# A change to a kernel

A Trainium2 kernel in raw Bass. Each change is traced through the code before it is run; then its result is given, and at the end why.

## The kernel

This version passes the check below. Parts that the changes do not touch are left out, as marked.

~~~python
import concourse.bass as bass
from concourse import mybir
from contextlib import ExitStack, contextmanager
def gps_layer_program(nc, x, row, col, weight, gnn_wT, gnn_b, qkv_wT, ln1_g, ln1_b, mix_w1T, mix_b1,
                      mix_w2T, mix_b2, ln2_g, ln2_b, router_w, router_b, exp_w1, exp_b1, exp_w2, exp_b2,
                      ffn_g, ffn_b, out, xg_dram):
    f32, bf16, i32, u32 = mybir.dt.float32, mybir.dt.bfloat16, mybir.dt.int32, mybir.dt.uint32
    f32r = mybir.dt.float32r
    ALU, ACT, AX = mybir.AluOpType, mybir.ActivationFunctionType, mybir.AxisListType
    P = 128
    N, C = out.shape
    TILES = x.shape[0] // P
    PAIRS = TILES // 2
    LAST = N - (TILES - 1) * P
    H, HD = 8, C // 8
    HH = H // 2
    CC = C // P
# ... lines 18 to 21 left out
    CAPACITY = float(-(-N * 5 // (4 * NE)))
    EK = row.shape[1]
    GC = 13
# ... lines 25 to 30 stand in the diff
    ROUNDS = 2 * PAIRS
    COLS = -(-(EK + TILES - 1) // HAND) * HAND
    TAIL = COLS // HAND - ROUNDS * HANDS
    assert TAIL == 2 and COLS <= 512
    VE = P + HH
    NH = TOPK * FJ
    BLK = 2 * P
# ... lines 38 to 42 left out
    with ctx:
        def sb(name, shape, dt=f32):
            return scope.enter_context(nc.sbuf_tensor(name, shape, dt))
        def sem(name):
            return ctx.enter_context(nc.semaphore(name))
        scope = ctx
        X = sb("X", [P, TILES * C])
        XN = sb("XN", [P, TILES * C])
        XS = sb("XS", [P, 2, C])
        ST = sb("ST", [P, TILES * 6])
        MV = sb("MV", [P, TILES, 2])
        SD = sb("SD", [P, TILES])
        RS = sb("RS", [P, TILES])
        NM = sb("NM", [P, TILES])
        ROWC = sb("ROWC", [P, 5, C])
        B2R, L2G, L2B, FG, FB = (ROWC[:, n, :] for n in range(5))
        carrier = sb("carrier", [P, 1])
        eps_ln = sb("eps_ln", [P, 1])
        ident = sb("ident", [P, P])
        iota = sb("iota", [P, P])
# ... lines 63 to 70 stand in the diff
        mhalf = sb("mhalf", [P, 1])
        scope = ctx.enter_context(ExitStack())
        until_ffn = scope
        XT = sb("XT", [P, CC, 2, P])
        XGS = sb("XGS", [P, 2, 2, C])
        QKVW = sb("QKVW", [P, CC, 3 * C])
        GW = sb("GW", [P, CC, C])
# ... lines 78 to 84 left out
        local_p = sb("local_p", [P, 1])
        local_i = sb("local_i", [P, 1], i32)
        hmask = sb("hmask", [P, VE])
# ... lines 88 to 92 left out
        BID = sb("BID", [1, ROUNDS + 1, -(-RC // 4) * 4], i32)
        VX = sb("VX", [P, 2, CC, VE])
        scope = ctx.enter_context(ExitStack())
        EROW = sb("EROW", [P, EK], i32)
        ECOL = sb("ECOL", [P, EK], i32)
        EW = sb("EW", [P, EK])
        EBI = sb("EBI", [P, EK], i32)
        EBF = sb("EBF", [P, EK], bf16)
        ELO = sb("ELO", [P, EK], i32)
        EPCI = sb("EPCI", [P, EK], i32)
        EPC = sb("EPC", [P, EK])
        SLOT = sb("SLOT", [P, EK])
        SLOTI = EBI
        TMPI = sb("TMPI", [P, EK], i32)
        LANE = sb("LANE", [P, EK])
        LCOL = sb("LCOL", [P, EK])
        JMAP = sb("JMAP", [P, NG])
# ... lines 110 to 135 stand in the diff
        CB = sb("CB", [P, TILES])
        CBD = sb("CBD", [P, TILES])
        CBP = sb("CBP", [P, 1])
        CMP = sb("CMP", [P, COLS])
# ... lines 140 to 202 left out
        W2H = sb("W2H", [P, NH, C], f32r)
        W2L = sb("W2L", [P, NH, C], f32r)
# ... lines 205 to 211 stand in the diff
        iota_ready = sem("iota_ready")
        pool_const = sem("pool_const")
        dve_const = sem("dve_const")
        stats_done = sem("stats_done")
# ... lines 216 to 223 stand in the diff
        xg_evac = [sem(f"xg_evac{s}") for s in range(2)]
        xg_out = [sem(f"xg_out{s}") for s in range(2)]
# ... lines 226 to 234 stand in the diff
        bid_sum = sem("bid_sum")
        bid_ready = sem("bid_ready")
# ... lines 237 to 316 left out
        block = ctx.enter_context(nc.Block())
        def tile(t):
# ... lines 319 to 326 stand in the diff
            return next(n for n, (lo, hi) in enumerate(BATCHES) if lo <= t < hi)
        def with_block(b):
            return [t for t in (AHEAD + 2 * b, AHEAD + 2 * b + 1) if t < TILES]
        iota_ps, ew_ps = bank[4][:, 0:P], bank[5][:, 0:EK]
# ... lines 331 to 336 left out
        class Chain:
            def __init__(self, eng, s):
                self.eng, self.s, self.n, self.local = eng, s, 0, 0
            def mark(self, ins):
                ins.then_inc(self.s, 1)
                self.n = self.n + 1
                self.local += 1
            def settle(self):
                self.eng.wait_ge(self.s, self.n)
            def link(self, ins):
                self.mark(ins)
                self.settle()
            @contextmanager
            def loop(self, trips, per, first=0):
                base = self.n
                with self.eng.Fori(first, first + trips) as i:
                    self.n, self.local = i * per + (base - first * per), 0
                    yield i
                    assert self.local == per, (self.local, per)
                self.n = base + trips * per
        @block.sync
        def _(sp):
# ... lines 359 to 366 stand in the diff
            sp.dma_start(W2[:, :, :], mix_w2T.rearrange("(c p) o -> p c o", p=P)).then_inc(w_in, 16)
            sp.dma_start(L1G[:, :], ln1_g).then_inc(w_in, 16)
            sp.dma_start(L1B[:, :], ln1_b).then_inc(w_in, 16)
            for dst, src in ((B2R, mix_b2), (L2G, ln2_g), (L2B, ln2_b),
                             (FG, ffn_g), (FB, ffn_b), (GNB[:, :], gnn_b)):
                sp.dma_start(dst, src.to_broadcast([P, C])).then_inc(w_in, 16)
            sp.dma_start(B1C[:, :], mix_b1).then_inc(w_in, 16)
            sp.dma_start(RW[:, :, :], router_w.rearrange("(c p) o -> p c o", p=P)).then_inc(w_in, 16)
            sp.dma_start(RB[:, :], router_b).then_inc(w_in, 16)
            def store_xg(h, q, n=2):
                for s in range(n):
                    sp.wait_ge(xg_evac[s], 2 * h + (q + 1))
# ... lines 379 to 391 left out
            for e, v in enumerate(chosen):
                sp.dma_start(FW2[:, e * FJ:(e + 1) * FJ, :], exp_w2[bass.ds(v, 1), :, :].rearrange("e (j p) d -> p (e j) d", p=P)).then_inc(down_in, 16)
            for e, v in enumerate(chosen):
                sp.dma_start(FB2[:, e, :], exp_b2[bass.ds(v, 1), :].to_broadcast([P, C])).then_inc(b2_in, 16)
            def store_out(b, s, rows=P):
                sp.wait_ge(yo_ready[s], b + 1)
                sp.dma_start(out[bass.ds((2 * b + s) * P, rows), :], YO[0:rows, s, :]).then_inc(out_done[s], 16)
# ... lines 399 to 402 left out
            for s in range(2):
                sp.wait_ge(out_done[s], 16 * (NBLK + (s == 0)))
        @block.gpsimd
        def _(pool):
            chain = Chain(pool, pool_step)
            chain.mark(pool.iota(iota_i[:, :], pattern=[[1, COLS]], base=0, channel_multiplier=0))
# ... lines 409 to 429 stand in the diff
                                              compare_op=ALU.is_ge, fill=0.0, base=base,
                                              pattern=[[hs, HH], [0, HD]], channel_multiplier=cm))
# ... lines 432 to 454 stand in the diff
                    pool.wait_ge(lh_ready, 4 * i + (s + 1))
                    if not first_of(i):
                        pool.wait_ge(grp_done, 4 * i + (s - 3))
                    pool.tensor_tensor(AS[:, s, :, LC:2 * LC], LH[:, s, :, :], per_chunk(EPC, i, s, LC), ALU.mult).then_inc(ap_ready, 1)
# ... lines 459 to 461 left out
            def gather(c):
                r, at = divmod(c, RC)
# ... lines 464 to 475 left out
            def residuals(t):
                pool.wait_ge(f_tp, t + 1)
                pool.tensor_tensor(XN[:, tile(t)], XN[:, tile(t)], B2C[:, :], ALU.add).then_inc(res_ready, 1)
                pool.tensor_tensor(X[:, tile(t)], X[:, tile(t)], FB, ALU.add).then_inc(res_ready, 1)
# ... lines 480 to 489 left out
            rstd3(TILES - 2, 1)
            rstd3(TILES - 1, 0)
# ... lines 492 to 528 stand in the diff
                if not first_of(i):
                    act.wait_ge(grp_done, 4 * i + (s - 3))
                act.wait_ge(oi_ready[2 - s], i + s // 2)
                for k in range(GC):
                    ins = act.activation(LD[:, k, :], iota[:, :], ACT.Abs, scale=-1.0, bias=LANE[:, bass.ds((4 * i + s) * GC + k, 1)])
                chain.link(ins)
                act.activation(OI[:, s, :, :], LD[:, :, :], ACT.Relu, scale=-1.0, bias=ones[:, 0:1]).then_inc(oi_ready[s], 1)
# ... lines 536 to 588 left out
            def b_normalise(i, slots):
# ... lines 590 to 592 left out
                for s in slots:
                    ins = act.activation(XS[:, s, :], TX[:, s, :], ACT.Identity, bias=NM2[:, s:s + 1],
                                         scale=RS2[:, 0, s:s + 1])
# ... lines 596 to 632 left out
            def ffn_deviation(n):
                lo, hi = BATCHES[n]
                act.wait_ge(f_var, n + 1)
                act.activation(SD[:, lo:hi], MV[:, lo:hi, 1], ACT.Sqrt, bias=eps_ln[:, 0:1]).then_inc(f_sd, 1)
            def ffn_normalise(ts):
                for t in ts:
                    act.wait_ge(f_rstd, batch_of(t) + 1)
                    act.activation(XN[:, tile(t)], X[:, tile(t)], ACT.Identity, bias=NM[:, t:t + 1],
                                   scale=RS[:, t:t + 1]).then_inc(f_xn, 1)
# ... lines 642 to 683 left out
        def _(dve):
# ... lines 685 to 691 left out
            def mean_and_variance(lo=0, hi=TILES):
# ... lines 693 to 695 left out
                chain.mark(V.tensor_tensor(rs, st[:, 1, :], st[:, 4, :], ALU.subtract))
                chain.mark(V.tensor_tensor(nm, st[:, 2, :], st[:, 5, :], ALU.add))
                chain.settle()
                chain.mark(V.tensor_scalar(MV[:, lo:hi, 0], sd, 0.5, None, ALU.mult))
# ... lines 700 to 818 stand in the diff
            chain.mark(V.tensor_scalar(TMPI[:, :], SLOTI[:, :], 7, None, ALU.arith_shift_right))
            chain.mark(V.tensor_scalar(SLOTI[:, :], SLOTI[:, :], P - 1, None, ALU.bitwise_and))
            chain.settle()
# ... lines 822 to 857 left out
            def targets(r, cols=RC):
                _, base = nc.values_load_multi_w_load_instructions(
# ... lines 860 to 864 left out
            def select(t, k):
                at = bass.ds(t * HAND + k, 1)
# ... lines 867 to 869 left out
            def add(base, c):
                pair, half = divmod(c, 2)
# ... lines 872 to 906 left out
            for c in range(CC):
                ins = V.tensor_tensor(KVM[:, c, :], bank[4][:, c * VE:(c + 1) * VE], hmask[:, :], ALU.mult)
# ... lines 909 to 946 left out
            def b_out(i, slots):
# ... lines 948 to 951 left out
                for s in slots:
                    ins = V.scalar_tensor_tensor(out=TN[:, s, :], in0=bank[3 + s][:, 0:C], scalar=MV2[:, 1, s, 0:1],
                                                 in1=L2G, op0=ALU.subtract, op1=ALU.mult)
                ins.then_inc(y_used, 1)
            def b_update(i, slots, r, h, k):
# ... lines 957 to 961 left out
                for s in slots:
                    xt = X[:, tile(2 * i + s)]
                    ins = V.scalar_tensor_tensor(out=xt, in0=TN[:, s, :], scalar=RS2[:, 1, s:s + 1], in1=xt,
# ... lines 965 to 1146 left out
        def _(pe):
            T = nc.tensor
            pe.wait_ge(gw_in, 16)
            pe.wait_ge(pool_const, 1)
            def transpose_tile(into, src):
# ... lines 1152 to 1200 stand in the diff
            def group(i, s):
                pe.wait_ge(as_ready, 4 * i + (s + 1))
# ... lines 1203 to 1208 left out
            def place(i, j):
# ... lines 1210 to 1212 left out
                T.matmul(bank[7][:, 0:COLS], GSP[:, j, :], OJ[:, j, :], start=False, stop=False, skip_group_check=True).then_inc(placed[j], 1)
# ... lines 1214 to 1226 left out
            T.matmul(bank[7][:, 0:COLS], zeros[:, :], iota_c[:, :], start=False, stop=True).then_inc(table_done, 1)
            def hand(r, h, js=range(HAND // 2)):
                t = r * HANDS + h
                for j in js:
# ... lines 1231 to 1236 left out
                    for u in range(2):
                        k = 2 * j + u
                        ins = T.matmul(bank[6 + pair % 2][:, u * C:(u + 1) * C], SEL[:, t % 2, k, :], RING[:, h * HAND + k, :],
                                       start=True, stop=True)
                    ins.then_inc(chunk_mm[pair % 2], 1)
# ... lines 1242 to 1249 stand in the diff
                for s in slots:
                    ins = transpose_tile(bank[0][:, s * C:(s + 1) * C], XN[:, tile(2 * i + s)])
# ... lines 1252 to 1435 left out
    get = lambda n: _np.asarray(inputs[n])
    x = get("x")
    n, c = x.shape
    tiles = -(-n // 128)
# ... lines 1440 to 1442 left out
        flat = _np.zeros(128 * chunks, a.dtype)
# ... lines 1444 to 1473 left out
~~~

## The check

Each version is built for the chip and then run in the instruction-level simulator with its race detector on. The run must end, and the outputs must be finite and agree with the reference within bounds. A version can fail by a data race, a semaphore race, a deadlock, NaN or inf, wrong values, a read of memory that it has not written, or a refusal by the build. The simulator fills memory that was never written with NaN and refuses most reads of bytes that still belong to an earlier tile. The race detector takes semaphore waits and drains, with what follows from them, as order. Queue order serves between TensorE's matmuls and transposes, except in the row-tile case below; on another engine it does not order a compute instruction's write after an earlier compute instruction's read, whatever the distance. It also counts as data races, when nothing orders them, two engines on one PSUM bank and 32-partition quadrant, reads included; two matmuls from different row tiles of one tiling mode into one bank and quadrant; and two Pool instructions in which different Q7 cores both read or both write the same 16 partitions, the cores being counted from each operand's start partition. A wait on an engine's compute instruction covers its earlier compute instructions. Most reads of SBUF or PSUM bytes last written under another tensor's name are refused, padding included.

## Change 1, to the kernel above

~~~diff
--- before.py
+++ after.py
@@ -25,6 +25,11 @@
     NG = EK // GC
     LC = 64
     assert NG * GC == EK and NG % 4 == 0 and TILES + GC + (TILES * (P - 1)) // P <= LC
+    GS = 4
+    SETS = NG // GS
+    CH = GS * GC
+    QS4, CQ = SETS // 2, 2 * CH
+    assert CQ <= P and CH <= P // 2 and QS4 * TILES <= 512 and 2 * SETS * TILES + TILES <= 512 and NG // 2 * TILES <= 512
     HAND = 6
     HANDS = 3
     RC = HANDS * HAND
@@ -63,8 +68,7 @@
         iota_c = sb("iota_c", [P, COLS])
         ones = sb("ones", [P, P])
         onesb = sb("onesb", [P, P], bf16)
-        from_here = sb("from_here", [P, P], bf16)
-        row0 = sb("row0", [P, P], bf16)
+        before_me = sb("before_me", [P, P], bf16)
         zeros = sb("zeros", [P, P])
         RW = sb("RW", [P, CC, NE])
         RB = sb("RB", [1, NE])
@@ -110,26 +114,30 @@
         JPAIR = sb("JPAIR", [P, NG // 2])
         sort_scope = scope
         scope = ctx.enter_context(ExitStack())
-        RESTART = sb("RESTART", [P, EK], bf16)
         OH = sb("OH", [P, TILES, EK], bf16)
-        SC = sb("SC", [P, TILES, EK], bf16)
-        NT = TILES * NG
-        CNT = sb("CNT", [P, TILES, NG])
-        Q1 = sb("Q1", [P, TILES, NG])
-        Q0 = sb("Q0", [P, TILES, NG])
-        RSB = sb("RSB", [P, TILES, NG])
-        Q1I = sb("Q1I", [P, TILES, NG], i32)
-        Q0I = sb("Q0I", [P, TILES, NG], i32)
-        QLI = sb("QLI", [P, TILES, NG], i32)
-        F0, F1 = Q0, Q1
-        TCH = sb("TCH", [P, NG, TILES])
-        LINC = sb("LINC", [P, NG, TILES])
-        LOFF = sb("LOFF", [P, NG, TILES])
-        RSG = sb("RSG", [P, NG, TILES])
-        TAB0 = sb("TAB0", [P, NG, TILES], bf16)
-        TAB1 = sb("TAB1", [P, NG, TILES], bf16)
-        DC = sb("DC", [P, NG, TILES])
-        DD = LINC
+        CNT = sb("CNT", [P, QS4, TILES], bf16)
+        TRI = sb("TRI", [P, 6, P], bf16)
+        PLACE = sb("PLACE", [P, GS, GC])
+        MKF = sb("MKF", [P, GC])
+        MK = sb("MK", [P, GC], bf16)
+        J1 = sb("J1", [P, GS])
+        SELJ = sb("SELJ", [P, GS, P], bf16)
+        RS8 = sb("RS8", [P, SETS, TILES])
+        F01I = sb("F01I", [P, 2, SETS, TILES], i32)
+        F01 = sb("F01", [P, 2, SETS, TILES])
+        TCH = sb("TCH", [P, SETS, TILES])
+        LINC = sb("LINC", [P, SETS, TILES])
+        LOFF = sb("LOFF", [P, SETS, TILES])
+        LREL = sb("LREL", [P, SETS, TILES])
+        S0 = sb("S0", [P, SETS, TILES])
+        S0I = sb("S0I", [P, SETS, TILES], i32)
+        TP = sb("TP", [P, SETS, TILES], bf16)
+        MT = sb("MT", [P, SETS, TILES, GC], bf16)
+        DC = sb("DC", [P, SETS, TILES])
+        DD = sb("DD", [P, SETS, TILES])
+        EE = sb("EE", [P, 2, SETS, GS, TILES])
+        LB = sb("LB", [P, NG, TILES])
+        DCB = sb("DCB", [P, NG, TILES])
         NBI = sb("NBI", [P, TILES], i32)
         NBF = sb("NBF", [P, TILES])
         CBI = sb("CBI", [P, TILES])
@@ -205,7 +213,7 @@
         HFH = [HFH0, sb("HFH1", [P, NH, BLK], f32r)]
         HFL = [HFL0, sb("HFL1", [P, NH, BLK], f32r)]
         bank = [ctx.enter_context(nc.psum_tensor(f"bank{n}", [P, 512], f32)) for n in range(8)]
-        x_in = sem("x_in")
+        x_in = [sem(f"x_in{n}") for n in range(2)]
         w_in = sem("w_in")
         gw_in = sem("gw_in")
         e_in = sem("e_in")
@@ -216,8 +224,7 @@
         aggr_done = sem("aggr_done")
         std_ready = sem("std_ready")
         rstd_ready = sem("rstd_ready")
-        xs_ready = [sem(f"xs_ready{s}") for s in range(2)]
-        xn_kept = [sem(f"xn_kept{s}") for s in range(2)]
+        xn_ready = sem("xn_ready")
         tp_done = [sem(f"tp_done{s}") for s in range(2)]
         xt_ready = [sem(f"xt_ready{s}") for s in range(2)]
         g_done = [sem(f"g_done{s}") for s in range(2)]
@@ -226,9 +233,18 @@
         dve_step = sem("dve_step")
         act_step = sem("act_step")
         pool_step = sem("pool_step")
+        oh_made = sem("oh_made")
         counted = sem("counted")
-        totals_done = sem("totals_done")
-        tables_ready = sem("tables_ready")
+        cnt_ready = sem("cnt_ready")
+        prefix_done = sem("prefix_done")
+        tp_ready = sem("tp_ready")
+        m_ready = sem("m_ready")
+        dd_ready = sem("dd_ready")
+        ee_ready = sem("ee_ready")
+        el_done = sem("el_done")
+        lb_ready = sem("lb_ready")
+        ed_done = sem("ed_done")
+        ed_read = sem("ed_read")
         rank_done = [sem(f"rank_done{s}") for s in range(2)]
         rank_read = [sem(f"rank_read{s}") for s in range(2)]
         bid_cmp = sem("bid_cmp")
@@ -319,8 +335,11 @@
             return bass.ds(t * C, C)
         def toks(t, n=P):
             return bass.ds(t * P, n)
+        X_PARTS = ((0, TILES // 2), (TILES // 2, TILES))
         BATCHES = ((0, 6), (6, 14), (14, 22), (22, TILES))
         AHEAD = 8
+        EL_AFTER, LB_AFTER, ED_AFTER, COLUMNS_AT, BID_AFTER, BID_AT = 7, 9, 11, 9, 17, 13
+        RANKS_PER_TILE = (2, 3)
         def turned_tile(t):
             return bank[t if t < 4 else 6 + t % 2][:, 0:C]
         def batch_of(t):
@@ -359,8 +378,9 @@
             sp.dma_start(EROW[:, :], row).then_inc(e_in, 16)
             sp.dma_start(ECOL[:, :], col).then_inc(e_in, 16)
             sp.dma_start(EW[:, :], weight).then_inc(e_in, 16)
-            sp.dma_start(X[:, :].rearrange("p (t c) -> p t c", c=C),
-                         x.rearrange("(t p) c -> p t c", p=P)).then_inc(x_in, 16)
+            for n, (lo, hi) in enumerate(X_PARTS):
+                sp.dma_start(X[:, lo * C:hi * C].rearrange("p (t c) -> p t c", c=C),
+                             x[lo * P:hi * P, :].rearrange("(t p) c -> p t c", p=P)).then_inc(x_in[n], 16)
             sp.dma_start(GW[:, :, :], gnn_wT.rearrange("(c p) o -> p c o", p=P)).then_inc(gw_in, 16)
             sp.dma_start(QKVW[:, :, :], qkv_wT.rearrange("(c p) o -> p c o", p=P)).then_inc(w_in, 16)
             sp.dma_start(W1[:, :, :], mix_w1T.rearrange("(c p) o -> p c o", p=P)).then_inc(w_in, 16)
@@ -409,21 +429,18 @@
             chain.mark(pool.iota(local_i[:, :], pattern=[[0, 1]], base=0, channel_multiplier=1))
             chain.settle()
             pool.tensor_copy(iota[:, :], iota_i[:, 0:P]).then_inc(iota_ready, 1)
-            for m in (ident, ones, zeros, onesb, from_here, row0, hmask):
-                chain.mark(pool.memset(m[:, :], {"ident": 0.0, "zeros": 0.0, "from_here": -1.0}.get(m.name, 1.0)))
-            chain.mark(pool.memset(RESTART[:, :], 1.0))
-            chain.mark(pool.memset(RSB[:, :, :], 1.0))
-            chain.mark(pool.memset(RSG[:, :, :], 1.0))
+            for m in (ident, ones, zeros, onesb, before_me, hmask):
+                chain.mark(pool.memset(m[:, :], 0.0 if m.name in ("ident", "zeros") else 1.0))
+            chain.mark(pool.memset(TRI[:, :, :], 1.0))
+            chain.mark(pool.memset(RS8[:, :, :], 1.0))
             chain.mark(pool.memset(eps_ln[:, :], EPS_LN))
             chain.mark(pool.memset(mhalf[:, :], -0.5))
             chain.mark(pool.memset(VX[:, :, :, :], 1.0))
             chain.settle()
             chain.mark(pool.affine_select(out=ident[:, :], in_=ident[:, :], compare_op=ALU.not_equal, fill=1.0,
                                           base=0, pattern=[[-1, P]], channel_multiplier=1))
-            chain.mark(pool.affine_select(out=from_here[:, :], in_=from_here[:, :], compare_op=ALU.is_ge, fill=0.0,
-                                          base=0, pattern=[[-1, P]], channel_multiplier=1))
-            chain.mark(pool.affine_select(out=row0[:, :], in_=row0[:, :], compare_op=ALU.is_ge, fill=0.0,
-                                          base=0, pattern=[[0, P]], channel_multiplier=-1))
+            chain.mark(pool.affine_select(out=before_me[:, :], in_=before_me[:, :], compare_op=ALU.is_ge, fill=0.0,
+                                          base=-1, pattern=[[1, P]], channel_multiplier=-1))
             for base, cm, hs in ((0, 1, -HD), (HD - 1, -1, HD)):
                 chain.link(pool.affine_select(out=hmask[:, 0:P].rearrange("p (h d) -> p h d", d=HD),
                                               in_=hmask[:, 0:P].rearrange("p (h d) -> p h d", d=HD),
@@ -432,23 +449,35 @@
                 chain.link(pool.affine_select(out=hmask[:, P:VE], in_=hmask[:, P:VE],
                                               compare_op=ALU.is_ge, fill=0.0, base=base,
                                               pattern=[[hs, HH]], channel_multiplier=cm))
-            chain.mark(pool.memset(RESTART[:, :].rearrange("p (g k) -> p g k", k=GC)[:, :, 0:1], 0.0))
-            chain.mark(pool.memset(RSB[:, :, 0:1], 0.0))
-            chain.mark(pool.memset(RSG[:, :, 0:1], 0.0))
+            chain.mark(pool.memset(RS8[:, :, 0:1], 0.0))
+            for h in range(2):
+                halves = TRI[:, h, :].rearrange("p (u c) -> p u c", u=2)
+                chain.mark(pool.affine_select(out=halves, in_=halves, compare_op=ALU.is_ge, fill=0.0,
+                                              base=h * CH - 1, pattern=[[0, 2], [1, P // 2]], channel_multiplier=-1))
+                for kind in range(2):
+                    for u in range(2):
+                        groups = TRI[:, 2 * (kind + 1) + h, u * P // 2:u * P // 2 + CH].rearrange("p (j k) -> p j k", k=GC)
+                        chain.mark(pool.affine_select(out=groups, in_=groups, compare_op=ALU.is_ge, fill=0.0,
+                                                      base=h * CH + kind * GC - 1, pattern=[[GC, GS], [0, GC]],
+                                                      channel_multiplier=-1))
             chain.settle()
             pool.tensor_copy(iota_c[:, :], iota_i[:, :]).then_inc(pool_const, 1)
-            def keep_xn(i, slots):
-                for s in slots:
-                    pool.wait_ge(xs_ready[s], i + 1)
-                    pool.tensor_copy(XN[:, tile(2 * i + s)], XS[:, s, :]).then_inc(xn_kept[s], 1)
-            with pool.Fori(0, PAIRS) as i:
-                keep_xn(i, (0, 1))
-            keep_xn(PAIRS, (0,))
-            for t in range(2):
-                pool.wait_ge(xs_ready[t], PAIRS + (t == 0))
+            def rank_table(n):
+                pool.tensor_tensor(MT[:, n, :, :], TP[:, n, :].rearrange("p (b o) -> p b o", o=1).to_broadcast([P, TILES, GC]),
+                                   MK[:, :].rearrange("p (o k) -> p o k", o=1).to_broadcast([P, TILES, GC]), ALU.mult).then_inc(m_ready, 1)
+            pool.wait_ge(tp_ready, 1)
+            for n in range(SETS):
+                rank_table(n)
+            pool.wait_ge(dd_ready, 1)
+            first_chunk = PLACE[0:P // 2, :, 0:1].rearrange("p (o j) k -> p o j k", o=1).to_broadcast([P // 2, SETS, GS, TILES])
+            for n, m in enumerate((LOFF, DD)):
+                pool.tensor_tensor(EE[0:P // 2, n, :, :, :],
+                                   m[0:P // 2, :, :].rearrange("p s (o b) -> p s o b", o=1).to_broadcast([P // 2, SETS, GS, TILES]),
+                                   first_chunk, ALU.mult).then_inc(ee_ready, 1)
             pool.wait_ge(w_in, WEIGHTS_IN)
             chain.link(pool.tensor_tensor(L2B, L2B, GNB[:, :], ALU.add))
-            with pool.Fori(0, TILES) as t:
+            for t in range(TILES):
+                pool.wait_ge(xn_ready, t + 1)
                 pool.tensor_tensor(X[:, tile(t)], X[:, tile(t)], L2B, ALU.add).then_inc(x_biased, 1)
             def columns_and_rows(i):
                 for s in range(4):
@@ -492,37 +521,41 @@
         @block.scalar
         def _(act):
             act.wait_ge(pool_const, 1)
+            act.activation(SD[0:1, 0:1], eps_ln[0:1, 0:1], ACT.Sqrt)
+            act.wait_ge(counted, 1)
+            act.copy(CNT[0:CQ, :, :], bank[6][0:CQ, 0:QS4 * TILES].rearrange("p (s b) -> p s b", b=TILES)).then_inc(cnt_ready, 1)
             act.wait_ge(aggr_done, 1)
             act.activation(SD[:, :], MV[:, :, 1], ACT.Sqrt, bias=eps_ln[:, 0:1]).then_inc(std_ready, 1)
             act.wait_ge(rstd_ready, 1)
-            def normalise(i, s):
-                act.wait_ge(tp_done[s], i)
-                act.wait_ge(xn_kept[s], i)
-                act.activation(XS[:, s, :], X[:, tile(2 * i + s)], ACT.Identity, bias=NM[:, bass.ds(2 * i + s, 1)],
-                               scale=RS[:, bass.ds(2 * i + s, 1)]).then_inc(xs_ready[s], 1)
-            def xg_evacuate(h, q, s):
-                act.wait_ge(g_done[s], 2 * h + (q + 1))
+            def normalise(t):
+                act.activation(XN[:, tile(t)], X[:, tile(t)], ACT.Identity, bias=NM[:, t:t + 1],
+                               scale=RS[:, t:t + 1]).then_inc(xn_ready, 1)
+            def xg_evacuate(t):
+                h, rest = divmod(t, 4)
+                q, s = divmod(rest, 2)
+                act.wait_ge(g_done[s], t // 2 + 1)
                 act.wait_ge(xg_out[q], h * 16)
                 act.copy(XGS[:, q, s, :], bank[1 + s][:, 0:C]).then_inc(xg_evac[s], 1)
-            def xg_tiles(i, slots, following, before=None):
-                for s in slots:
-                    act.wait_ge(tp_done[s], i + 1)
-                    act.wait_ge(g_done[s], i)
-                    act.copy(XT[:, :, s, :], bank[3 * s][:, 0:C].rearrange("p (c n) -> p c n", n=P)).then_inc(xt_ready[s], 1)
-                    if before:
-                        xg_evacuate(*before, s)
-                    if s in following:
-                        normalise(i + 1, s)
-            normalise(0, 0)
-            normalise(0, 1)
-            xg_tiles(0, (0, 1), (0, 1))
-            with act.Fori(0, PAIRS // 2 - 1) as h:
-                for q in range(2):
-                    xg_tiles(2 * h + (q + 1), (0, 1), (0, 1), before=(h, q))
-            xg_tiles(PAIRS - 1, (0, 1), (0,), before=(PAIRS // 2 - 1, 0))
-            xg_tiles(PAIRS, (0,), (), before=(PAIRS // 2 - 1, 1))
-            xg_evacuate(PAIRS // 2 - 1, 1, 1)
-            xg_evacuate(PAIRS // 2, 0, 0)
+            def xg_tile(t):
+                s = t % 2
+                act.wait_ge(tp_done[s], t // 2 + 1)
+                act.wait_ge(g_done[s], t // 2)
+                act.copy(XT[:, :, s, :], bank[3 * s][:, 0:C].rearrange("p (c n) -> p c n", n=P)).then_inc(xt_ready[s], 1)
+                if t >= 2:
+                    xg_evacuate(t - 2)
+                if t + 2 < TILES:
+                    normalise(t + 2)
+            normalise(0)
+            normalise(1)
+            for t in range(TILES):
+                xg_tile(t)
+                if t == LB_AFTER:
+                    for n in range(2):
+                        act.wait_ge(el_done, n + 1)
+                        act.copy(LB[:, n * NG // 2:(n + 1) * NG // 2, :],
+                                 bank[6 + n][:, 0:NG // 2 * TILES].rearrange("p (g b) -> p g b", b=TILES)).then_inc(lb_ready, 1)
+            xg_evacuate(TILES - 2)
+            xg_evacuate(TILES - 1)
             chain = Chain(act, act_step)
             act.wait_ge(lanes_ready, 1)
             def lanes(i, s):
@@ -700,119 +733,119 @@
                 chain.mark(V.scalar_tensor_tensor(out=rs, in0=rs, scalar=0.25, in1=rs, op0=ALU.mult, op1=ALU.mult))
                 chain.settle()
                 return V.scalar_tensor_tensor(out=MV[:, lo:hi, 1], in0=nm, scalar=1.0 / C, in1=rs, op0=ALU.mult, op1=ALU.add)
-            UN = 5
-            assert TILES % UN == 0
             def tile_statistics(t, done):
                 V.bn_stats(ST[:, bass.ds(t * 6, 6)], X[:, tile(t)]).then_inc(done, 1)
-            def statistics(tiles, done):
-                with dve.Fori(0, tiles // UN) as n:
-                    for m in range(UN):
-                        tile_statistics(n * UN + m, done)
+            dve.wait_ge(iota_ready, 1)
+            chain.link(V.tensor_scalar(local_i[:, :], local_i[:, :], LC - 1, None, ALU.bitwise_and))
+            chain.link(V.tensor_copy(local_p[:, :], local_i[:, :]))
+            chain.link(V.tensor_scalar(PLACE[:, :, :].rearrange("p j k -> p (j k)"), iota[:, 0:CH], local_p[:, 0:1], None, ALU.is_equal))
+            chain.mark(V.tensor_reduce(MKF[:, :], PLACE[:, :, :].rearrange("p j k -> p k j"), AX.X, ALU.add))
+            chain.link(V.tensor_reduce(J1[:, :], PLACE[:, :, :], AX.X, ALU.add))
+            chain.mark(V.tensor_copy(MK[:, :], MKF[:, :]))
+            chain.mark(V.tensor_copy(SELJ[:, :, :], J1[:, :].rearrange("p (j o) -> p j o", o=1).to_broadcast([P, GS, P])))
             dve.wait_ge(e_in, 48)
-            chain.mark(V.tensor_scalar(EBI[:, :], EROW[:, :], 7, None, ALU.arith_shift_right))
-            chain.mark(V.tensor_scalar(ELO[:, :], EROW[:, :], P - 1, None, ALU.bitwise_and))
-            chain.mark(V.tensor_scalar(EPCI[:, :], ECOL[:, :], 7, None, ALU.arith_shift_left))
-            chain.settle()
-            chain.mark(V.tensor_copy(EBF[:, :], EBI[:, :]))
-            chain.link(V.tensor_tensor(TMPI[:, :], EPCI[:, :], ELO[:, :], ALU.bitwise_or))
-            chain.link(V.tensor_copy(EPC[:, :], TMPI[:, :]))
-            dve.wait_ge(iota_ready, 1)
-            with chain.loop(TILES // UN, UN) as n:
-                for m in range(UN):
-                    b = n * UN + m
-                    chain.mark(V.tensor_scalar(OH[:, bass.ds(b, 1), :].rearrange("p a k -> p (a k)"), EBF[:, :],
-                                               iota[:, bass.ds(b, 1)], None, ALU.is_equal))
-            dve.wait_ge(x_in, 16)
-            statistics(TILES, stats_done)
+            chain.link(V.tensor_scalar(EBI[:, :], EROW[:, :], 7, None, ALU.arith_shift_right))
+            chain.link(V.tensor_copy(EBF[:, :], EBI[:, :]))
+            for b in range(TILES):
+                V.tensor_scalar(OH[:, b, :], EBF[:, :], iota[:, b:b + 1], None, ALU.is_equal).then_inc(oh_made, 1)
+            for n, (lo, hi) in enumerate(X_PARTS):
+                dve.wait_ge(x_in[n], 16)
+                for t in range(lo, hi):
+                    tile_statistics(t, stats_done)
             dve.wait_ge(stats_done, TILES)
             mean_and_variance().then_inc(aggr_done, 1)
             chain.settle()
             dve.wait_ge(pool_const, 1)
-            def running_counts(b):
-                V.tensor_tensor_scan(SC[:, bass.ds(b, 1), :].rearrange("p a k -> p (a k)"), RESTART[:, :],
-                                     OH[:, bass.ds(b, 1), :].rearrange("p a k -> p (a k)"), 0.0,
-                                     ALU.mult, ALU.add).then_inc(counted, 1)
-            for b in range(UN - 2):
-                running_counts(b)
+            flat = lambda m: m[:, :, :].rearrange("p a b -> p (a b)")
+            flat2 = lambda m: m[:, :, :, :].rearrange("p a b c -> p (a b c)")
+            NQ01 = 2 * SETS * TILES
+            dve.wait_ge(prefix_done, 1)
+            chain.mark(V.tensor_copy(flat2(F01I), bank[4][:, 0:NQ01]))
+            chain.mark(V.tensor_scalar(NBF[:, :], bank[4][:, NQ01:NQ01 + TILES], float(P - 1), None, ALU.add))
+            chain.settle()
             dve.wait_ge(std_ready, 1)
             chain.link(V.reciprocal(RS[:, :], SD[:, :]))
             V.scalar_tensor_tensor(out=NM[:, :], in0=MV[:, :, 0], scalar=-1.0, in1=RS[:, :],
                                    op0=ALU.mult, op1=ALU.mult).then_inc(rstd_ready, 1)
-            for b in range(UN - 2, UN):
-                running_counts(b)
-            with dve.Fori(1, TILES // UN) as n:
-                for m in range(UN):
-                    running_counts(n * UN + m)
-            dve.wait_ge(totals_done, 1)
-            HB = TILES // 2
-            chain.mark(V.tensor_copy(CNT[:, 0:HB, :], bank[4][:, 0:HB * NG].rearrange("p (b g) -> p b g", g=NG)))
-            chain.link(V.tensor_copy(CNT[:, HB:TILES, :], bank[5][:, 0:(TILES - HB) * NG].rearrange("p (b g) -> p b g", g=NG)))
-            flat = lambda m: m[:, :, :].rearrange("p a b -> p (a b)")
-            gb = lambda m: m[:, :, :].rearrange("p b g -> p g b")
-            chain.link(V.tensor_tensor_scan(flat(Q1), flat(RSB), flat(CNT), 0.0, ALU.mult, ALU.add))
-            chain.mark(V.tensor_tensor(flat(Q0), flat(Q1), flat(CNT), ALU.subtract))
-            chain.mark(V.tensor_copy(flat(Q1I), flat(Q1)))
-            chain.mark(V.tensor_scalar(NBF[:, :], Q1[:, :, NG - 1], float(P - 1), None, ALU.add))
-            chain.settle()
-            chain.mark(V.tensor_copy(flat(Q0I), flat(Q0)))
+            chain.mark(V.tensor_scalar(flat2(F01I), flat2(F01I), 7, None, ALU.arith_shift_right))
             chain.mark(V.tensor_copy(NBI[:, :], NBF[:, :]))
             chain.settle()
-            chain.mark(V.tensor_scalar(flat(QLI), flat(Q0I), P - 1, None, ALU.bitwise_and))
-            chain.mark(V.tensor_scalar(flat(Q0I), flat(Q0I), 7, None, ALU.arith_shift_right))
-            chain.mark(V.tensor_scalar(flat(Q1I), flat(Q1I), 7, None, ALU.arith_shift_right))
+            chain.mark(V.tensor_copy(flat2(F01), flat2(F01I)))
             chain.mark(V.tensor_scalar(NBI[:, :], NBI[:, :], 7, None, ALU.arith_shift_right))
             chain.settle()
-            chain.mark(V.tensor_copy(flat(F0), flat(Q0I)))
-            chain.mark(V.tensor_copy(flat(F1), flat(Q1I)))
-            chain.mark(V.tensor_copy(TAB0[:, :, :], gb(QLI)))
+            F0, F1 = F01[:, 0, :, :].rearrange("p a b -> p (a b)"), F01[:, 1, :, :].rearrange("p a b -> p (a b)")
+            chain.mark(V.scalar_tensor_tensor(out=flat(TCH), in0=F1, scalar=1.0, in1=F0, op0=ALU.add, op1=ALU.subtract))
             chain.mark(V.tensor_copy(NBF[:, :], NBI[:, :]))
             chain.settle()
-            chain.mark(V.tensor_tensor(flat(F1), flat(F1), flat(F0), ALU.subtract))
+            chain.mark(V.tensor_tensor_scan(flat(LINC), flat(RS8), flat(TCH), 0.0, ALU.mult, ALU.add))
             chain.mark(V.tensor_tensor_scan(CBI[:, :], ones[:, 0:TILES], NBF[:, :], 0.0, ALU.mult, ALU.add))
             chain.settle()
-            chain.mark(V.tensor_scalar(TCH[:, :, :], gb(F1), 1.0, None, ALU.add))
+            chain.mark(V.tensor_tensor(flat(LOFF), flat(LINC), flat(TCH), ALU.subtract))
             chain.mark(V.tensor_tensor(CB[:, :], CBI[:, :], NBF[:, :], ALU.subtract))
             chain.settle()
+            chain.mark(V.tensor_tensor(flat(LREL), flat(LOFF), F0, ALU.subtract))
             chain.mark(V.tensor_tensor(CBD[:, :], CB[:, :], ident[:, 0:TILES], ALU.mult))
-            chain.link(V.tensor_tensor_scan(flat(LINC), flat(RSG), flat(TCH), 0.0, ALU.mult, ALU.add))
+            chain.settle()
+            chain.mark(V.scalar_tensor_tensor(out=flat(S0), in0=flat(LREL), scalar=float(P), in1=bank[7][:, 0:SETS * TILES],
+                                              op0=ALU.mult, op1=ALU.add))
             chain.mark(V.tensor_reduce(CBP[:, :], CBD[:, :], AX.X, ALU.add))
-            chain.mark(V.tensor_tensor(flat(LOFF), flat(LINC), flat(TCH), ALU.subtract))
-            chain.mark(V.tensor_tensor(DC[:, :, :], gb(F0), CB[:, :].rearrange("p (o b) -> p o b", o=1).to_broadcast([P, NG, TILES]), ALU.add))
-            chain.settle()
-            V.tensor_scalar(flat(TAB1), flat(LOFF), float(P), None, ALU.mult).then_inc(tables_ready, 1)
+            chain.settle()
+            chain.link(V.tensor_copy(flat(S0I), flat(S0)))
+            for half, mask in ((0, P - 1), (1, (LC - 1) * P)):
+                rows = flat(S0I)[half * P // 2:(half + 1) * P // 2, :]
+                chain.mark(V.tensor_scalar(rows, rows, mask, None, ALU.bitwise_and))
+            chain.settle()
+            V.tensor_copy(flat(TP), flat(S0I)).then_inc(tp_ready, 1)
             V.tensor_scalar(CMP[:, :], iota_c[:, :], CBP[:, 0:1], None, ALU.is_ge).then_inc(bid_cmp, 1)
-            chain.link(V.tensor_tensor(flat(DC), flat(DC), flat(LOFF), ALU.subtract))
-            chain.mark(V.tensor_copy(DD[:, :, 0:1], DC[:, :, 0:1]))
-            chain.mark(V.tensor_tensor(DD[:, :, 1:TILES], DC[:, :, 1:TILES], DC[:, :, 0:TILES - 1], ALU.subtract))
-            chain.mark(V.tensor_scalar(local_i[:, :], local_i[:, :], LC - 1, None, ALU.bitwise_and))
-            chain.settle()
-            chain.link(V.tensor_copy(local_p[:, :], local_i[:, :]))
-            chain.link(V.scalar_tensor_tensor(out=flat(DC), in0=flat(LOFF), scalar=local_p[:, 0:1], in1=flat(DD),
-                                              op0=ALU.is_le, op1=ALU.mult))
-            chain.link(V.tensor_reduce(JMAP[:, :], DC[:, :, :], AX.X, ALU.add))
-            chain.link(V.tensor_scalar(JMAP[:, :], JMAP[:, :], local_p[:, 0:1], None, ALU.add))
-            for u in range(2):
-                of_u = JMAP[u * LC:(u + 1) * LC, :].rearrange("p (g u) -> p g u", u=2)[:, :, u]
-                chain.mark(V.tensor_copy(JPAIR[u * LC:(u + 1) * LC, :], of_u))
-            dve.wait_ge(bid_sum, 1)
-            whole = ROUNDS * RC
-            chain.link(V.tensor_scalar(BID[0:1, 0:ROUNDS, 0:RC], bank[6][0:1, 0:whole].rearrange("p (r c) -> p r c", c=RC),
-                                       -1.0, float(C), ALU.add, ALU.mult))
-            V.tensor_scalar(BID[0:1, ROUNDS, 0:COLS - whole], bank[6][0:1, whole:COLS],
-                            -1.0, float(C), ALU.add, ALU.mult).then_inc(bid_ready, 1)
-            dve.wait_ge(bid_ready, 1)
+            chain.link(V.tensor_tensor(DC[:, :, :], CB[:, :].rearrange("p (o b) -> p o b", o=1).to_broadcast([P, SETS, TILES]),
+                                       LREL[:, :, :], ALU.subtract))
+            V.tensor_tensor(DD[:, :, 1:TILES], DC[:, :, 1:TILES], DC[:, :, 0:TILES - 1], ALU.subtract)
+            V.tensor_copy(DD[:, :, 0:1], DC[:, :, 0:1]).then_inc(dd_ready, 1)
+            chain.mark(V.tensor_scalar(ELO[:, :], EROW[:, :], P - 1, None, ALU.bitwise_and))
+            chain.link(V.tensor_scalar(EPCI[:, :], ECOL[:, :], 7, None, ALU.arith_shift_left))
+            chain.link(V.tensor_tensor(TMPI[:, :], EPCI[:, :], ELO[:, :], ALU.bitwise_or))
+            chain.link(V.tensor_copy(EPC[:, :], TMPI[:, :]))
+            def group_columns():
+                half = NG // 2
+                for n in range(2):
+                    dve.wait_ge(lb_ready, n + 1)
+                    dve.wait_ge(ed_done, n + 1)
+                    part = slice(n * half, (n + 1) * half)
+                    V.scalar_tensor_tensor(out=DCB[:, part, :].rearrange("p g b -> p (g b)"),
+                                           in0=LB[:, part, :].rearrange("p g b -> p (g b)"), scalar=local_p[:, 0:1],
+                                           in1=bank[6 + n][:, 0:half * TILES], op0=ALU.is_le, op1=ALU.mult).then_inc(ed_read, 1)
+                dve.wait_ge(ed_read, 2)
+                chain.link(V.tensor_reduce(JMAP[:, :], DCB[:, :, :], AX.X, ALU.add))
+                chain.link(V.tensor_scalar(JMAP[:, :], JMAP[:, :], local_p[:, 0:1], None, ALU.add))
+                for u in range(2):
+                    of_u = JMAP[u * LC:(u + 1) * LC, :].rearrange("p (g u) -> p g u", u=2)[:, :, u]
+                    chain.mark(V.tensor_copy(JPAIR[u * LC:(u + 1) * LC, :], of_u))
+                chain.settle()
+            def column_buckets():
+                dve.wait_ge(bid_sum, 1)
+                whole = ROUNDS * RC
+                chain.link(V.tensor_scalar(BID[0:1, 0:ROUNDS, 0:RC], bank[6][0:1, 0:whole].rearrange("p (r c) -> p r c", c=RC),
+                                           -1.0, float(C), ALU.add, ALU.mult))
+                V.tensor_scalar(BID[0:1, ROUNDS, 0:COLS - whole], bank[6][0:1, whole:COLS],
+                                -1.0, float(C), ALU.add, ALU.mult).then_inc(bid_ready, 1)
+                dve.wait_ge(bid_ready, 1)
             def slot_rank(g):
                 at = lambda s: bass.ds((2 * g + s) * GC, GC)
                 so_far = chain.n
                 for s in range(2):
                     dve.wait_ge(rank_done[s], g + 1)
-                    dve.wait_ge(dve_step, so_far - 1 + s)
+                    if g:
+                        dve.wait_ge(dve_step, so_far - 1 + s)
                     V.tensor_tensor(PRD[:, s, :, :], bank[4 + s][:, 0:TILES * GC].rearrange("p (b k) -> p b k", k=GC),
                                     OH[:, :, at(s)], ALU.mult).then_inc(rank_read[s], 1)
                 for s in range(2):
                     dve.wait_ge(rank_read[s], g + 1)
                     chain.mark(V.tensor_reduce(SLOT[:, at(s)], PRD[:, s, :, :].rearrange("p b k -> p k b"), AX.X, ALU.add))
-            with chain.loop(NG // 2, 2) as g:
+            for g in range(NG // 2):
+                if g == COLUMNS_AT:
+                    group_columns()
+                if g == BID_AT:
+                    column_buckets()
                 slot_rank(g)
             chain.settle()
             chain.link(V.tensor_copy(SLOTI[:, :], SLOT[:, :]))
@@ -1152,49 +1185,83 @@
                 for c in range(CC):
                     ins = T.transpose(into[:, c * P:(c + 1) * P], src[:, c * P:(c + 1) * P], ident[:, :])
                 return ins
-            def transpose_xn(i, s):
-                pe.wait_ge(xs_ready[s], i + 1)
-                pe.wait_ge(xt_ready[s], i)
-                transpose_tile(bank[3 * s], XS[:, s, :]).then_inc(tp_done[s], 1)
-            def xg_tiles(i, slots, following):
-                for s in slots:
-                    pe.wait_ge(xt_ready[s], i + 1)
-                    pe.wait_ge(xg_evac[s], i)
-                    for c in range(CC):
-                        ins = T.matmul(bank[1 + s][:, 0:C], XT[:, c, s, :], GW[:, c, :], start=(c == 0), stop=(c == CC - 1))
-                    ins.then_inc(g_done[s], 1)
-                    if s in following:
-                        transpose_xn(i + 1, s)
-            BEFORE = PAIRS // 3
-            transpose_xn(0, 0)
-            transpose_xn(0, 1)
-            with pe.Fori(0, BEFORE) as i:
-                xg_tiles(i, (0, 1), (0, 1))
-            HB = TILES // 2
-            pe.wait_ge(counted, TILES)
-            last_k = SC[:, :, :].rearrange("p b (g k) -> p b g k", k=GC)[:, :, :, GC - 1]
-            T.matmul(bank[4][:, 0:HB * NG], onesb[:, :], last_k[:, 0:HB, :], start=True, stop=True)
-            T.matmul(bank[5][:, 0:(TILES - HB) * NG], onesb[:, :], last_k[:, HB:TILES, :], start=True, stop=True).then_inc(totals_done, 1)
-            with pe.Fori(BEFORE, PAIRS - 1) as i:
-                xg_tiles(i, (0, 1), (0, 1))
-            xg_tiles(PAIRS - 1, (0, 1), (0,))
-            xg_tiles(PAIRS, (0,), ())
-            pe.wait_ge(bid_cmp, 1)
-            T.matmul(bank[6][0:1, 0:COLS], ones[0:TILES, 0:1], CMP[0:TILES, :], start=True, stop=True).then_inc(bid_sum, 1)
-            pe.wait_ge(tables_ready, 1)
-            def rank(g, s):
-                G = 2 * g + s
-                pe.wait_ge(rank_read[s], g)
-                at = bass.ds(G * GC, GC)
-                ps = bank[4 + s][:, 0:TILES * GC]
-                tab = lambda m: m[:, bass.ds(G, 1), :].rearrange("p g (b o) -> p (g b) o", o=1).to_broadcast([P, TILES, GC])
-                T.matmul(ps, onesb[:, :], SC[:, :, at], start=True, stop=False)
-                T.matmul(ps, from_here[:, :], OH[:, :, at], start=False, stop=False)
-                T.matmul(ps, row0[:, :], tab(TAB0), start=False, stop=False)
-                T.matmul(ps, row0[:, :], tab(TAB1), start=False, stop=True).then_inc(rank_done[s], 1)
-            with pe.Fori(0, NG // 2) as g:
-                rank(g, 0)
-                rank(g, 1)
+            for b in range(TILES):
+                pe.wait_ge(oh_made, b + 1)
+                for s in range(QS4):
+                    ins = T.matmul(bank[6][0:CQ, s * TILES + b:s * TILES + b + 1], OH[:, b, s * CQ:(s + 1) * CQ], onesb[:, 0:1],
+                                   start=True, stop=True)
+            ins.then_inc(counted, 1)
+            def transpose_xn(t):
+                s = t % 2
+                pe.wait_ge(xn_ready, t + 1)
+                pe.wait_ge(xt_ready[s], t // 2)
+                transpose_tile(bank[3 * s], XN[:, tile(t)]).then_inc(tp_done[s], 1)
+            def xg_tile(t):
+                s = t % 2
+                pe.wait_ge(xt_ready[s], t // 2 + 1)
+                pe.wait_ge(xg_evac[s], t // 2)
+                for c in range(CC):
+                    ins = T.matmul(bank[1 + s][:, 0:C], XT[:, c, s, :], GW[:, c, :], start=(c == 0), stop=(c == CC - 1))
+                ins.then_inc(g_done[s], 1)
+                if t + 2 < TILES:
+                    transpose_xn(t + 2)
+            pe.wait_ge(cnt_ready, 1)
+            of_sets = bank[7][:, 0:SETS * TILES].rearrange("p (s h b) -> p h s b", h=2, b=TILES)
+            of_groups = bank[4][:, 0:2 * SETS * TILES].rearrange("p (n s h b) -> p n h s b", n=2, h=2, b=TILES)
+            for h in range(2):
+                T.matmul(of_sets[:, h, :, :], TRI[0:CQ, h, :], CNT[0:CQ, :, :], start=True, stop=False)
+                for kind in range(2):
+                    T.matmul(of_groups[:, kind, h, :, :], TRI[0:CQ, 2 * (kind + 1) + h, :], CNT[0:CQ, :, :], start=True, stop=False)
+            for s in range(QS4):
+                T.matmul(bank[4][:, 2 * SETS * TILES:(2 * SETS + 1) * TILES], onesb[0:CQ, :], CNT[0:CQ, s, :],
+                         start=(s == 0), stop=(s == QS4 - 1))
+            for s in range(QS4 - 1):
+                lo, n = 2 * (s + 1), SETS - 2 * (s + 1)
+                last = s == QS4 - 2
+                sets = CNT[0:CQ, s:s + 1, :].to_broadcast([CQ, n, TILES])
+                for kind in range(2):
+                    at = (kind * SETS + lo) * TILES
+                    T.matmul(bank[4][:, at:at + n * TILES], onesb[0:CQ, :], sets, start=False, stop=last, skip_group_check=True)
+                ins = T.matmul(bank[7][:, lo * TILES:SETS * TILES], onesb[0:CQ, :], sets, start=False, stop=last, skip_group_check=True)
+            ins.then_inc(prefix_done, 1)
+            def rank(g):
+                pe.wait_ge(m_ready, 2 * g // GS + 1)
+                for s in range(2):
+                    G = 2 * g + s
+                    if g:
+                        pe.wait_ge(rank_read[s], g)
+                    ps = bank[4 + s][:, 0:TILES * GC]
+                    T.matmul(ps, before_me[:, :], OH[:, :, G * GC:(G + 1) * GC], start=True, stop=False)
+                    T.matmul(ps, SELJ[:, G % GS, :], MT[:, G // GS, :, :], start=False, stop=True).then_inc(rank_done[s], 1)
+            def spread(n, done):
+                pe.wait_ge(ee_ready, n + 1)
+                for half in range(2):
+                    if n:
+                        pe.wait_ge(lb_ready, half + 1)
+                    T.matmul(bank[6 + half][:, 0:NG // 2 * TILES], ones[0:P // 2, :],
+                             EE[0:P // 2, n, half * SETS // 2:(half + 1) * SETS // 2, :, :].rearrange("p s j b -> p (s j b)"),
+                             start=True, stop=True).then_inc(done, 1)
+            def bucket_of_columns():
+                pe.wait_ge(bid_cmp, 1)
+                pe.wait_ge(ed_read, 2)
+                T.matmul(bank[6][0:1, 0:COLS], ones[0:TILES, 0:1], CMP[0:TILES, :], start=True, stop=True).then_inc(bid_sum, 1)
+            transpose_xn(0)
+            transpose_xn(1)
+            ranked = 0
+            for t in range(TILES):
+                xg_tile(t)
+                if t == EL_AFTER:
+                    spread(0, el_done)
+                if t == ED_AFTER:
+                    spread(1, ed_done)
+                if t == BID_AFTER:
+                    bucket_of_columns()
+                while ranked < min(NG // 2, RANKS_PER_TILE[0] * (t + 1) // RANKS_PER_TILE[1]):
+                    rank(ranked)
+                    ranked += 1
+            while ranked < NG // 2:
+                rank(ranked)
+                ranked += 1
             pe.wait_ge(bid_ready, 1)
             T.matmul(bank[6][:, 0:COLS], zeros[:, :], iota_c[:, :], start=True, stop=False)
             T.matmul(bank[7][:, 0:COLS], zeros[:, :], iota_c[:, :], start=True, stop=False)
@@ -1242,8 +1309,6 @@
             pe.wait_ge(w_in, WEIGHTS_IN)
             pe.wait_ge(slots_ready, 1)
             T.matmul(bank[4][:, 0:CC * VE], zeros[:, :], iota_c[:, 0:CC * VE], start=True, stop=False)
-            for s in range(2):
-                pe.wait_ge(xn_kept[s], PAIRS + (s == 0))
             def a_transpose(i, slots):
                 if i:
                     pe.wait_ge(a_xt, i)
~~~

### Trace

1. The diff, in order.
- New constants GS=4, SETS, CH=52, QS4, CQ=104.
- from_here and row0 give way to before_me; the sort tiles are replaced (CNT bf16, TRI, PLACE, MK, SELJ, F01, TP, MT, EE, LB, DCB).
- x_in becomes two semaphores; xs_ready and xn_kept give way to xn_ready; ten new sort semaphores are added.
- X loads in two parts.
- Pool builds TRI, MT, EE; keep_xn goes; the X bias loop waits on xn_ready.
- ACT gains a warm-up Sqrt into SD, the CNT copy from bank 6, normalise straight into XN, and LB copies from banks 6 and 7.
- DVE: counts come from banks 4 and 7, group_columns and column_buckets move inside the rank loop.
- PE: count matmuls into bank 6, prefix matmuls into banks 4 and 7, new rank, spread, bucket_of_columns.
- The final xn_kept waits go.

2. Sizes. The old `UN = 5; assert TILES % UN == 0`, the odd tile count (`keep_xn(PAIRS, (0,))`), BATCHES reaching past 22 and `TILES + 13 + TILES*127//128 <= 64` give TILES=25. NG is not printed. `TILES*NG` split over two banks gave 13·NG ≤ 512, so NG ≤ 36 with NG%4==0. QS4 = SETS//2 must cover all of EK, so NG=32 fits: SETS=8, QS4=4, EK=416=4·104. The new asserts hold: 104 ≤ 128, 52 ≤ 64, 100, 425 and 400 ≤ 512.

3. Count matmuls. Each writes one column `s*25+b` of bank 6 with `start=True, stop=True` and nothing accumulates, so cleared bits do no harm. ACT waits `counted` ≥ 1, on the last matmul, then copies columns 0:100, all written. Counts are at most 128, exact in bf16. PE waits `cnt_ready` before reading CNT.

4. Prefix matmuls, bank 4, in issue order. Columns of `of_groups[:, kind, h]` are (kind·8 + 2s + h)·25 + b.
- h=0, kind 0: start=True, writes sets 0,2,4,6 of columns 0:200.
- h=0, kind 1: start=True, the same in 200:400.
- h=1, kinds 0 and 1: start=True each, the odd sets.
- Totals loop: columns 400:425, `start=(s == 0)`, four matmuls.
- Carry loop, s=0,1,2: lo=2,4,6, n=6,4,2, columns (kind·8+lo)·25 onward, `start=False`.

5. Do the carry matmuls add to the in-quarter prefixes, as intended? The Trainium skill, "PSUM — Partial Sum Buffer", states that a matmul with first_mm clears the written-bits of the whole 2 KiB bank on the quadrants it writes, and that a matmul without it overwrites where the bit is clear. All outputs here span 128 partitions (lhsT has 128 columns). The totals matmul at s=0 has start=True and is the last such in bank 4, so it clears the bits of columns 0:400. The carry matmul at s=0 then overwrites columns 50:200 and 250:400 with the total of quarter 0; s=1 and s=2 add on top. The TRI terms survive only for sets 0 and 1. For sets 2 to 7, F0 and F1 both hold only the carry, so TCH = F1+1−F0 = 1 everywhere there.

6. Bank 7 has the same shape of fault. h=0 writes even sets with start=True; h=1 with start=True clears the bank's bits and sets only the odd sets. The carry at s=0 covers sets 2 to 7: it adds on 3,5,7 and overwrites 2,4,6. The h=0 term for even sets is lost, so S0, TP, MT and SLOT are wrong. The simulator follows these bits. All bytes are written and finite.

7. Does the builder refuse this first? The TRI matmuls open groups with `start=True, stop=False` several times in one bank, without `skip_group_check`. The first is bank 7 h=0, then bank 4 kind 0, then bank 4 kind 1 opening while kind 0 is still open. A group check exists, as the keyword shows, but its rule is not printed and the Trainium skill does not say. The totals group also stops at s=3 normally. A refusal here stays possible but cannot be shown from the printed lines.

8. Bank 4 hand-over. DVE reads bank 4 after `prefix_done`, settles, then raises `rstd_ready`. PE's rank(0) comes at t=1 (2·2//3=1), after transpose_xn(0) waited `xn_ready`, which follows `rstd_ready`. Bank 7 is read for S0 before `tp_ready`; Pool's EE follows `tp_ready` and `dd_ready`, and spread(0) waits `ee_ready` ≥ 1. Both orders close.

9. Deadlock check. rank(0) waits `m_ready` ← `tp_ready` ← DVE, which needs `std_ready` and `prefix_done`. DVE group_columns at g=9 needs `ed_done` from PE at t=11; ranks before that point number 2·11//3=7, needing `rank_read` ≤ 6, which DVE gives before g=9. spread(1) waits `lb_ready`, given by ACT after xg_tile(9), needing PE's el_done after its t=7; ACT xg_tile(9) needs tp_done for tile 9 and g_done of tile 7, both earlier. rank(10) needs `rank_read` ≥ 10, after group_columns, already fed. bucket_of_columns at t=17 follows 11 ranks and waits `ed_read` ≥ 2; DVE at g=13 waits `bid_sum`, reachable. No cycle forms.

10. Banks 6 and 7 in spread. spread(0) half 1 writes bank 7 while ACT waits el_done ≥ 1 to read bank 6: different banks. spread(1) waits `lb_ready` per half; DVE waits `ed_done`. bucket_of_columns waits `ed_read` ≥ 2. Ordered.

11. ACT warm-up. It writes SD[0,0] with no increment; the later full SD write comes after waits on `counted` and `aggr_done` only, none on ACT's own instructions. The old mean_and_variance also uses sd as DVE scratch (`sd` in line 699). Is the DVE write of SD ordered after the warm-up? DVE runs mean_and_variance before `pool_const` and `prefix_done`, with no wait tracing to ACT; if sd is a view of SD, the two writes to SD[0,0] are unordered. The line defining sd is left out, so this remains open as a possible race.

12. Other new operands. local_i is written by the Pool iota, settled before `iota_ready`. The DD copy follows the DD subtract on disjoint columns, and a wait on `dd_ready` covers both. The X bias on Pool waits `xn_ready` ≥ t+1, after ACT's read and the statistics. The EE ops read and write partitions 0:64 from start 0; the two Pool ops use matching cores. XN for a_transpose is covered by transpose_xn's waits up to 25.

13. Weighing. The lost PSUM partial sums of steps 5 and 6 are certain on every schedule and give finite wrong slots; BID comes from the totals, which stay right, so its bounds should hold. The SD race of step 11 and a group-check refusal of step 7 would come earlier but rest on unseen lines. The forecast is wrong values.

Verdict before the run: it gives wrong values (chance of passing: 6 in 100).

### Result

The version failed with a data race.

~~~text
RaceCondition: Single-core race (core 0)
WRITE(SD) without proper synchronization with prior op WRITE(SD) which is Activation instruction #1, but this WRITE is only synchronized with Activation instructions through #0.
Prior Instruction I-2052 : ACT Activation wait:S[pool_const]>=1 out=[dt.float32@SD_set:[[25, 1], [1, 1]]] in=[dt.float32@eps_ln_set:[[1, 1], [1, 1]], 0, 1, 0] func=ActivationFunctionType.Sqrt 
Current Instruction I-3603 : DVE TensorTensor wait:S[stats_done]>=25 out=[dt.float32@SD_set:[[25, 128], [1, 25]]] in=[dt.float32@ST_set+1:[[150, 128], [6, 25]], dt.float32@ST_set+4:[[150, 128], [6, 25]]] op=AluOpType.add  update:S[dve_step]++1
~~~

## Trying a fix

Step 11 found it: ACT I-2052, the warm-up Sqrt, and DVE I-3603, adding with `stats_done` >= 25, both write SD unordered. `XN[0:1, 0:1]` gives the warm-up a destination without an early foreign writer. Steps 5 and 6 also need one clearing matmul per prefix bank.

~~~diff
--- before.py
+++ after.py
@@ -522,5 +522,5 @@
         def _(act):
             act.wait_ge(pool_const, 1)
-            act.activation(SD[0:1, 0:1], eps_ln[0:1, 0:1], ACT.Sqrt)
+            act.activation(XN[0:1, 0:1], eps_ln[0:1, 0:1], ACT.Sqrt)
             act.wait_ge(counted, 1)
             act.copy(CNT[0:CQ, :, :], bank[6][0:CQ, 0:QS4 * TILES].rearrange("p (s b) -> p s b", b=TILES)).then_inc(cnt_ready, 1)
@@ -1209,19 +1209,23 @@
             of_sets = bank[7][:, 0:SETS * TILES].rearrange("p (s h b) -> p h s b", h=2, b=TILES)
             of_groups = bank[4][:, 0:2 * SETS * TILES].rearrange("p (n s h b) -> p n h s b", n=2, h=2, b=TILES)
+            prefix_banks = ((4, (2 * SETS + 1) * TILES), (7, SETS * TILES))
+            for n, used in prefix_banks:
+                T.matmul(bank[n][:, 0:used], zeros[:, :], iota_c[:, 0:used], start=True, stop=False)
             for h in range(2):
-                T.matmul(of_sets[:, h, :, :], TRI[0:CQ, h, :], CNT[0:CQ, :, :], start=True, stop=False)
+                T.matmul(of_sets[:, h, :, :], TRI[0:CQ, h, :], CNT[0:CQ, :, :], start=False, stop=False, skip_group_check=True)
                 for kind in range(2):
-                    T.matmul(of_groups[:, kind, h, :, :], TRI[0:CQ, 2 * (kind + 1) + h, :], CNT[0:CQ, :, :], start=True, stop=False)
+                    T.matmul(of_groups[:, kind, h, :, :], TRI[0:CQ, 2 * (kind + 1) + h, :], CNT[0:CQ, :, :], start=False, stop=False, skip_group_check=True)
             for s in range(QS4):
                 T.matmul(bank[4][:, 2 * SETS * TILES:(2 * SETS + 1) * TILES], onesb[0:CQ, :], CNT[0:CQ, s, :],
-                         start=(s == 0), stop=(s == QS4 - 1))
+                         start=False, stop=False, skip_group_check=True)
             for s in range(QS4 - 1):
                 lo, n = 2 * (s + 1), SETS - 2 * (s + 1)
-                last = s == QS4 - 2
                 sets = CNT[0:CQ, s:s + 1, :].to_broadcast([CQ, n, TILES])
                 for kind in range(2):
                     at = (kind * SETS + lo) * TILES
-                    T.matmul(bank[4][:, at:at + n * TILES], onesb[0:CQ, :], sets, start=False, stop=last, skip_group_check=True)
-                ins = T.matmul(bank[7][:, lo * TILES:SETS * TILES], onesb[0:CQ, :], sets, start=False, stop=last, skip_group_check=True)
+                    T.matmul(bank[4][:, at:at + n * TILES], onesb[0:CQ, :], sets, start=False, stop=False, skip_group_check=True)
+                T.matmul(bank[7][:, lo * TILES:SETS * TILES], onesb[0:CQ, :], sets, start=False, stop=False, skip_group_check=True)
+            for n, used in prefix_banks:
+                ins = T.matmul(bank[n][:, 0:used], zeros[:, :], iota_c[:, 0:used], start=False, stop=True)
             ins.then_inc(prefix_done, 1)
             def rank(g):
~~~

DVE writes SD first, and ACT writes `XN[0:1, 0:1]` again only after `rstd_ready`, which follows `std_ready`. One zero product opens 425 columns of bank 4 and 200 of bank 7, so every later sum adds. The idiom is the one the kernel already uses on bank 7, `skip_group_check` included. The remaining risk is another race that the first message hid, in left-out lines or among the new semaphores; passing is more likely than not. Chance of passing: 72 in 100.

The patched version passed the check.

The pass confirms that nothing the patch left as it was breaks the check, though the patched version was not run on a chip. Moving the warm-up to `XN[0:1, 0:1]` cures the race: it removes the shared bytes, adds no wait and gives up no overlap. Some lines are left out, so that no other engine touches XN early rests on the printed lines and on the pass. The bank 4 and 7 hunks were not tested alone, so the run does not prove that they were needed.

## Why change 1 failed

The rule comes from the check: only semaphore waits and drains, with what follows from them, order two engines. Before the change ACT first wrote SD after `act.wait_ge(aggr_done, 1)`, and `aggr_done` follows DVE's use of `sd`.

A chip is exposed too. The Trainium skill, "Trainium Architecture — The Big Picture", says engines synchronize only through semaphores. A warm-up that lands between the DVE write of SD and the read of `sd` that forms `MV[:, lo:hi, 0]` would corrupt the mean of partition 0, tile 0 (not run).

The lost PSUM prefixes were never run to wrong values.

The trace in hindsight. Step 11 reached the pair and rightly noted that the line defining `sd` is left out. Step 13 went wrong in the ranking. It granted that the race "would come earlier" and still chose wrong values, treating the alias as no more than an open question.

The printed lines made the alias likely. `rs`, `nm` and `sd` appear together in `mean_and_variance(lo, hi)`, their names match the tiles RS, NM and SD, and `V.tensor_scalar(MV[:, lo:hi, 0], sd, 0.5, None, ALU.mult)` reads `sd` before `aggr_done`, so DVE had to write it first. With that alias, no wait orders the pair on any schedule, and the detector stops before any output is compared.

The build did not make the refusal left open in step 7. The failing run stopped at the race, so it does not show whether a group check at run time would have objected later. The patched version passes with other flags, so it does not settle that either. Step 1 miscounts: the diff adds eleven sort semaphores (`oh_made`, `cnt_ready`, `prefix_done`, `tp_ready`, `m_ready`, `dd_ready`, `ee_ready`, `el_done`, `lb_ready`, `ed_done`, `ed_read`), not ten. Step 6 says too much of the even sets: no carry matmul touches set 0, and clearing its bits leaves its data, so the h=0 term is lost for sets 2, 4 and 6 only.

To carry over. When a change adds a dummy or warm-up instruction, list every instruction that writes or reads its destination, on every engine, its own included (off TensorE, or there in the row-tile case), and in PSUM every other engine's access to the same bank and quadrant, scratch aliases inside helpers included, and find the waits or drains that order them. Rank a likely unordered pair above a wrong-value fault, because the race detector stops the run before outputs are compared.
